# A change to a kernel

A Trainium2 kernel in Tile for eight cores. Each change is traced through the code before it is run; then its result is given, and at the end why.

## The inputs

From the reference program:

~~~python
kernel_name = 'mk_decoder_preln_d1_seqx_r4_0ad0e3'
~~~

The reference program's inputs, by name, type and shape, before any split over the cores:

~~~text
x: bfloat16 [8, 512, 256]
ctx_512: bfloat16 [8, 512, 128]
L0_attn_W_qkv: bfloat16 [768, 256]
L0_attn_b_qkv: bfloat16 [768]
L0_attn_W_out: bfloat16 [256, 256]
L0_attn_b_out: bfloat16 [256]
L0_xattn_Wk: bfloat16 [256, 256]
L0_xattn_bk: bfloat16 [256]
L0_xattn_Wq: bfloat16 [256, 256]
L0_xattn_bq: bfloat16 [256]
L0_xattn_Wv: bfloat16 [256, 256]
L0_xattn_bv: bfloat16 [256]
L0_xattn_Wck: bfloat16 [128, 256]
L0_xattn_bck: bfloat16 [256]
L0_xattn_Wcq: bfloat16 [256, 256]
L0_xattn_bcq: bfloat16 [256]
L0_xattn_Wcv: bfloat16 [128, 256]
L0_xattn_bcv: bfloat16 [256]
L0_xattn_Wp: bfloat16 [256, 256]
L0_xattn_bp: bfloat16 [256]
L0_ffn_Wg: bfloat16 [256, 16]
L0_ffn_w1: bfloat16 [16, 256, 1024]
L0_ffn_w2: bfloat16 [16, 1024, 256]
~~~

## The kernel

This version passes the check below. Parts that the changes do not touch are left out, as marked.

~~~python
import numpy as np
import ml_dtypes
import concourse.bass as bass
import concourse.tile as tile
from concourse import mybir
from concourse.libnrt import PhysicalAddress, get_dma_mask_from_physical, logical_to_physical_core_id
F32 = mybir.dt.float32
F16 = mybir.dt.float16
BF = mybir.dt.bfloat16
I32 = mybir.dt.int32
ALU = mybir.AluOpType
ACTF = mybir.ActivationFunctionType
AX = mybir.AxisListType
PSUM = bass.MemoryType.PSUM
NH = 16
BLK = 64
NOV = 7
NSLOT = NH * BLK + NOV * BLK
NPAIR = 12
CAP = 256
NRES = 13
LO, HI = 1e-30, 1e30
def input_shard_spec():
    ax = ("core_a", "core_b", "hbm")
    return {"x": (ax, None, None), "ctx_512": (ax, None, None)}
def _constants():
    p = np.arange(128)
    rot = np.zeros((128, 256), np.float32)
    for h in range(8):
        for j in range(16):
            rot[h * 16 + j, h * 32 + j] = 1.0
        for i in range(8):
            rot[h * 16 + 2 * i + 1, h * 32 + 16 + 2 * i] = -1.0
            rot[h * 16 + 2 * i, h * 32 + 16 + 2 * i + 1] = 1.0
    dup = np.zeros((128, 128), np.float32)
    for r in range(4):
        for j in range(16):
            for a in (0, 16):
                for b in (0, 16):
                    dup[r * 32 + a + j, r * 32 + b + j] = 1.0
    ident = np.eye(128, dtype=np.float32)
    upper = (p[:, None] < p[None, :]).astype(np.float32)
    ones = np.ones((128, 128), np.float32)
    theta = (1.0 / np.float32(10000.0) ** (np.arange(8, dtype=np.float32) / 8)).astype(np.float32)
    fr = np.arange(512, dtype=np.float32)[:, None] * theta[None, :]
    cs = np.zeros((128, 512), np.float32)
    for r in range(4):
        for j in range(16):
            cs[r * 32 + j] = np.cos(fr[:, j // 2])
            cs[r * 32 + 16 + j] = np.sin(fr[:, j // 2])
    b16a = np.concatenate([ident, rot], 1).astype(ml_dtypes.bfloat16)
    b16b = np.concatenate([upper, ones], 1).astype(ml_dtypes.bfloat16)
    h16 = np.concatenate([ident, dup], 1).astype(np.float16)
    mask4 = (p[:, None] // 32 == np.arange(16)[None, :] % 4).astype(np.float32)
    par = (p[:, None] // 16 % 2 == np.arange(2)[None, :]).astype(np.float32)
    mask8 = (p[:, None] // 16 == np.arange(16)[None, :] % 8).astype(np.float32)
    pidx = p[:, None] + 128.0 * np.arange(NPAIR)[None, :] + 1.0
    e64 = np.broadcast_to(np.arange(16) * float(BLK) + 1.0, (128, 16))
    eidx = np.broadcast_to(np.arange(16) + 100.0, (128, 16))
    thr = np.broadcast_to(np.arange(1, 4) * float(BLK), (128, 3))
    kk = np.broadcast_to(np.arange(NOV) * 1.0, (128, NOV))
    one16 = np.ones((128, 16))
    parts = (("ident", ident), ("pidx", pidx), ("e64", e64), ("eidx", eidx), ("thr", thr), ("kk", kk), ("one16", one16), ("ones", ones), ("mask8", mask8), ("mask4", mask4), ("par", par))
    f32 = np.concatenate([a for _, a in parts], 1).astype(np.float32)
    offs = {}
    o = 0
    for n, a in parts:
        offs[n] = (o, o + a.shape[1])
        o += a.shape[1]
    lower = (np.arange(8)[None, :] < np.arange(8)[:, None]).astype(np.float32)
    return b16a, b16b, h16, cs, np.ascontiguousarray(f32), offs, lower
def kernel(tc, ins, outs):
    nc = tc.nc
    out = outs[0]
    V, S, G, T = nc.vector, nc.scalar, nc.gpsimd, nc.tensor
# ... lines 76 to 81 left out
    d_low = nc.inline_tensor(lower_np, name="cst_low")
    pid = nc.sync.partition_id()
    W = lambda n: ins["L0_attn_" + n]
    X = lambda n: ins["L0_xattn_" + n]
    w1d, w2d, wgd = ins["L0_ffn_w1"], ins["L0_ffn_w2"], ins["L0_ffn_Wg"]
    import contextlib
    from collections import deque
    es = contextlib.ExitStack()
    with es:
        pool = lambda name, bufs=1, **k: es.enter_context(tc.tile_pool(name=name, bufs=bufs, **k))
        per = pool("per")
        wp = pool("ffnw")
        x2 = per.tile([128, 4, 256], F32, name="x2")
        xn3 = per.tile([128, 4, 256], F16, name="xn3")
        ohb = per.tile([128, 4, 16], BF, name="ohb")
        gate = per.tile([128, 4], F32, name="gate")
        lg3 = per.tile([128, 16], F32, name="lg3")
        st3 = per.tile([128, 4], F32, name="st3")
        lall = per.tile([128, 12, 16], F32, name="lall")
        cf = per.tile([128, f32_np.shape[1]], F32, name="cf")
        cba = per.tile([128, 384], BF, name="cba")
        cbb = per.tile([128, 256], BF, name="cbb")
        iota_h = per.tile([128, NSLOT], F16, name="iota_h")
        ch = per.tile([128, h16_np.shape[1]], F16, name="ch")
        low = per.tile([1, 8], F32, name="low")
        mhalf = per.tile([128, 4], F32, name="mhalf")
        cfs = lambda n: cf[:, fo[n][0]:fo[n][1]]
        ident_b, rot_b, upper_b, ones_b = cba[:, 0:128], cba[:, 128:384], cbb[:, 0:128], cbb[:, 128:256]
        ident_h, dup_h = ch[:, 0:128], ch[:, 128:256]
        w1s = wp.tile([128, NRES, 2, 1024], BF, name="w1s")
        w2s = wp.tile([128, NRES, 8, 256], BF, name="w2s")
        def attention_phase():
            at = contextlib.ExitStack()
            with at:
                ap_ = at.enter_context(tc.tile_pool(name="att", bufs=1))
                wk = at.enter_context(tc.tile_pool(name="wk", bufs=2))
                pp = at.enter_context(tc.tile_pool(name="pp", bufs=6))
                psS = at.enter_context(tc.tile_pool(name="psS", bufs=2, space=PSUM))
                psA = at.enter_context(tc.tile_pool(name="psA", bufs=2, space=PSUM))
                psM = at.enter_context(tc.tile_pool(name="psM", bufs=2, space=PSUM))
                _phase(ap_, wk, pp, psS, psA, psM)
        def _phase(ap_, wk, pp, psS, psA, psM):
            ET = mybir.EngineType
# ... lines 125 to 128 left out
            def mm_ps(shape, dt=F32):
                return psM.tile(shape, dt, name="mm", tag="mm")
            x_bf = ap_.tile([128, 4, 256], BF, name="x_bf", tag="sx")
            nc.sync.dma_start(out=x_bf[:], in_=ins["x"][0].rearrange("(t p) d -> p t d", p=128))
            nc.sync.dma_start(out=cba[:], in_=d_b16a[:, :])
            wqkv = ap_.tile([128, 6, 256], BF, name="wqkv", tag="sh3")
            nc.scalar.dma_start(out=wqkv[:], in_=W("W_qkv")[:, :].rearrange("(r p) d -> p r d", p=128))
            cs = ap_.tile([128, 512], F32, name="cs", tag="cs")
            nc.scalar.dma_start(out=cs[:], in_=d_cs[:, :])
            nc.sync.dma_start(out=ch[:], in_=d_h16[:, :])
            bv6 = ap_.tile([6, 128], BF, name="bv6", tag="bv6")
            nc.sync.dma_start(out=bv6[:], in_=W("b_qkv")[:].rearrange("(r p) -> r p", p=128))
            bias_bc = ap_.tile([128, 5, 256], BF, name="bias_bc")
            for i, ap in enumerate((W("b_qkv")[512:768], W("b_out")[:])):
                nc.sync.dma_start(out=bias_bc[:, i, :], in_=ap.partition_broadcast(128))
            wout = ap_.tile([128, 2, 256], BF, name="wout", tag="wout")
            nc.sync.dma_start(out=wout[:], in_=W("W_out")[:, :].rearrange("(r p) d -> p r d", p=128))
            ctx_bf = ap_.tile([128, 4, 128], BF, name="ctx_bf", tag="ctx_bf")
            nc.sync.dma_start(out=ctx_bf[:], in_=ins["ctx_512"][0].rearrange("(t p) d -> p t d", p=128))
            bv8 = ap_.tile([8, 128], BF, name="bv8")
# ... lines 149 to 151 left out
            for n in ("Wck", "Wcv", "Wcq", "Wk", "Wq", "Wv", "Wp"):
                k = 1 if n in ("Wck", "Wcv") else 2
                xw[n] = ap_.tile([128, k, 256], BF, name="x" + n)
# ... lines 155 to 159 left out
            wg_b = ap_.tile([128, 2, 16], BF, name="wg_b")
# ... lines 161 to 167 left out
            def ln_stats(src, mv):
                st = wk.tile([128, 6], F32, name="st")
                V.bn_stats(st[:], src)
                V.bn_aggr(mv, st[:])
            def ln_rstd(var, n):
                rs = wk.tile([128, n], F32, name="rs%d" % n)
                G.tensor_scalar_add(rs[:], var, 1e-5)
                rinst[0] = G.tensor_tensor(rs[:], rs[:], mhalf[:, 0:n], op=ALU.pow)
                return rs
            def evac(eng, dst, src):
                if eng is S:
                    S.copy(dst, src)
                else:
                    V.tensor_copy(dst, src)
            def transpose_to(dst, src, ident, dt, eng):
                ps = mm_ps([128, 2, 128], dt)
                for kt in range(2):
                    T.transpose(ps[:, kt, :], src[:, kt * 128:(kt + 1) * 128], ident)
                evac(eng, dst, ps[:])
            qbds = [ap_.tile([128, 16, 128], F16, name="qbd%d" % i) for i in range(3)]
            kT1 = ap_.tile([128, 4, 512], F16, name="kT1")
            qT1 = ap_.tile([128, 4, 512], F16, name="qT1")
            V1 = ap_.tile([128, 4, 16, 17], F16, name="V1")
            wqkT = ap_.tile([128, 2, 2, 512], F16, name="wqkT", tag="sh4a")
            xvT = ap_.tile([128, 2, 768], F16, name="xvT", tag="sh4b")
            xnT = xvT[:, :, 0:512]
            wvT = xvT[:, :, 512:768]
            woT = ap_.tile([128, 2, 256], F16, name="woT")
            x1 = ap_.tile([128, 4, 256], F32, name="x1")
# ... lines 197 to 200 left out
            def warm(n, cols=512):
                for _ in range(n):
                    T.matmul(dps[:, 0:cols], lhsT=qbds[1][:, 0, :], rhs=qbds[1][:, 1:1 + cols // 128, :], start=True, stop=True)
            dps = psA.tile([128, 512], F32, name="av", tag="av")
# ... lines 205 to 207 left out
            mv4 = ap_.tile([128, 4, 2], F32, name="mv4")
            rs4 = []
            for h in range(2):
                sts = [wk.tile([128, 6], F32, name="st") for _ in range(2)]
# ... lines 212 to 215 left out
                rs = wk.tile([128, 2], F32, name="rs2")
# ... lines 217 to 221 left out
            pst = psA.tile([128, 4, 2, 128], F16, name="av", tag="av")
            def xnorm(t):
                V.tensor_scalar(xns[:, t, :], x_bf[:, t, :], mv4[:, t, 0:1], rs4[t // 2][:, t % 2:t % 2 + 1], op0=ALU.subtract, op1=ALU.mult)
            wps = [psS.tile([128, 2, 2, 256], F32, name="s", tag="s") for _ in range(2)]
            def wrot(which, r):
                for kt in range(2):
                    T.matmul(wps[which][:, r, kt], lhsT=wqkv[:, 2 * which + r, kt * 128:(kt + 1) * 128], rhs=rot_b, start=True, stop=True)
            def wevac(eng, which, r):
                evac(eng, wqkT[:, which, :, r * 256:(r + 1) * 256], wps[which][:, r])
            def xnt(h, eng):
                for t in (2 * h, 2 * h + 1):
                    for kt in range(2):
                        T.transpose(pst[:, t, kt, :], xns[:, t, kt * 128:(kt + 1) * 128], ident_h)
                evac(eng, xnT[:, :, h * 256:(h + 1) * 256].rearrange("p k (t q) -> p k t q", t=2), pst[:, 2 * h:2 * h + 2].rearrange("p t k q -> p k t q"))
# ... lines 236 to 243 left out
            bcol = ap_.tile([128, 6], BF, name="bcol")
# ... lines 245 to 252 left out
            bext = ap_.tile([128, 2, 4], F32, name="bext")
            S.copy(bext[:], bext_ps[:])
            xnt(1, V)
            G.memset(qbds[2][:], 0.0)
            def wtrans(dst, src, base, eng):
                ps = mm_ps([128, 2, 256], BF)
                for kt in range(2):
                    for r in range(2):
                        T.transpose(ps[:, kt, r * 128:(r + 1) * 128], src[:, base + r, kt * 128:(kt + 1) * 128], ident_b)
                evac(eng, dst, ps[:])
            qas = {}
            def projq(g, c0, c1):
                ps = mm_ps([128, c1 - c0])
                for kt in range(2):
                    T.matmul(ps[:], lhsT=wqkT[:, 0, kt, g * 128:(g + 1) * 128], rhs=xnT[:, kt, c0:c1], start=kt == 0, stop=kt == 1)
                qas[g] = wk.tile([128, 512], F16, name="qa")
                V.scalar_tensor_tensor(qas[g][:, c0:c1], ps[:], bext[:, 0, g:g + 1], cs[:, c0:c1], op0=ALU.add, op1=ALU.mult)
            def projk(g):
                ps = mm_ps([128, 512])
                for kt in range(2):
                    T.matmul(ps[:], lhsT=wqkT[:, 1, kt, g * 128:(g + 1) * 128], rhs=xnT[:, kt, :], start=kt == 0, stop=kt == 1)
                V.scalar_tensor_tensor(kT1[:, g, :], ps[:], bext[:, 1, g:g + 1], cs[:], op0=ALU.add, op1=ALU.mult)
            def dupq(g, c0, c1):
                ps = mm_ps([128, c1 - c0])
                T.matmul(ps[:], lhsT=dup_h, rhs=qas[g][:, c0:c1], start=True, stop=True)
                S.copy(qT1[:, g, c0:c1], ps[:])
            def projv1(t):
                ps = mm_ps([128, 256])
                for kt in range(2):
                    T.matmul(ps[:], lhsT=xnT[:, kt, t * 128:(t + 1) * 128], rhs=wvT[:, kt, :], start=kt == 0, stop=kt == 1)
                V.tensor_tensor(V1[:, t, :, 0:16], hv(ps[:]), bview(0), op=ALU.add)
            def build1(t, buf, g=None, G_=None):
                b4 = buf[:].rearrange("p (G r a) q -> p G r a q", r=4, a=2)
                for r in range(4):
                    rows = slice(32 * r, 32 * r + 32)
                    if g is not None:
                        V.tensor_copy(b4[rows, g // 2, r, g % 2, :], qT1[rows, g, t * 128:(t + 1) * 128])
                    elif G_ is not None:
                        V.tensor_copy(b4[rows, G_, r, :, :], qT1[rows, 2 * G_:2 * G_ + 2, t * 128:(t + 1) * 128])
                    else:
                        V.tensor_copy(b4[rows, :, r, :, :], qT1[rows, :, t * 128:(t + 1) * 128].rearrange("p (G a) q -> p G a q", a=2))
            def build2(qT, t, buf):
                b4 = buf[:].rearrange("p (G r a) q -> p G r a q", r=4, a=2)
                for r in range(4):
                    rows = slice(32 * r, 32 * r + 32)
                    V.tensor_copy(b4[rows, :, r, :, :], qT[rows, :, :, t * 128:(t + 1) * 128])
# ... lines 299 to 301 left out
            def step(ent):
                try:
                    d = next(ent[0])
                    ent[1] = clock[0] + (1 if d is None else d)
                except StopIteration:
                    bg.remove(ent)
            def add_bg(gen, delay=1, key=None):
                bg.append([gen, clock[0] + delay, key])
            def pump():
                clock[0] += 1
                for ent in bg:
                    if ent[1] <= clock[0]:
                        step(ent)
                        return
            def require(key):
                while key not in done:
                    step(([e for e in bg if e[2] == key] or bg)[0])
            def scores(kT, qbd, hpg, causal, t, banks):
                ps = psS.tile([128, 2, 4, 128], F32, name="s", tag="s")
# ... lines 321 to 326 left out
                P = pp.tile([128, 2, 4, 128], BF, name="P", tag="P")
# ... lines 328 to 330 left out
                return P
            def av(P, Vx, acc, banks, first, last):
                for b, (h0, g, k) in enumerate(banks):
                    for r in range(4):
                        T.matmul(acc[:, h0 + r, :], lhsT=P[:, b, r, :], rhs=Vx[:, k, h0 + r, :], start=first and b == 0 and r == 0, stop=last and b == len(banks) - 1 and r == 3, skip_group_check=True)
            pend = []
            def flush(now):
                while True:
                    due = [e for e in pend if e[0] <= now]
                    if not due:
                        return
                    e = min(due, key=lambda x: x[0])
                    pend.remove(e)
                    e[1]()
            def attention(kT, qbd, Vx, t, hpg, causal, idx, finish, hook, pre, lag=2):
                acc = psA.tile([128, 16, 17], F32, name="av", tag="av")
# ... lines 347 to 352 left out
                for i, banks in enumerate(us):
                    pre(i)
                    P = scores(kT, qbd, hpg, causal, t, banks)
                    flush(clock[0])
                    def go(P=P, banks=banks):
                        issued[0] += 1
                        av(P, Vx, acc, banks, issued[0] == 1, issued[0] == len(us))
                        if issued[0] == len(us):
                            add_bg(finish(acc, idx), 3, "xp%d" % idx)
# ... lines 362 to 365 left out
            def normalise(acc, idx, dst):
                rec = wk.tile([128, 16, 1], F32, name="rec")
                V.reciprocal(rec[:], acc[:, :, 16:17])
                V.tensor_copy(lall[:, idx, :], acc[:, :, 16])
                V.tensor_tensor(dst, acc[:, :, 0:16], rec[:].to_broadcast([128, 16, 16]), op=ALU.mult)
            def out_proj(o, w, dst, res):
                oT = wk.tile([128, 2, 128], F16, name="oT")
                transpose_to(oT[:], o, ident_h, F16, V)
                yield 2
                ps = mm_ps([128, 256])
                for kt in range(2):
                    T.matmul(ps[:], lhsT=oT[:, kt, :], rhs=w[:, kt, :], start=kt == 0, stop=kt == 1)
                V.tensor_tensor(dst, ps[:], res, op=ALU.add)
            kTc = ap_.tile([128, 2, 512], F16, name="kTc")
            V2 = ap_.tile([128, 4, 16, 17], F16, name="V2", tag="sh3")
            VC = ap_.tile([128, 4, 16, 17], F16, name="VC", tag="sx")
            b8 = ap_.tile([128, 8], F32, name="b8")
            bm = ap_.tile([128, 2, 8], F32, name="bm")
# ... lines 384 to 397 left out
            def context():
                cT = ap_.tile([128, 4, 128], BF, name="cT")
# ... lines 400 to 416 left out
            kT2 = ap_.tile([128, 2, 512], F16, name="kT2")
            qT2 = ap_.tile([128, 2, 2, 512], F16, name="qT2", tag="sh4a")
            qTc = ap_.tile([128, 2, 2, 512], F16, name="qTc", tag="sh4b")
            x1b = x2
            def tl(a, t):
                return a[:, t] if isinstance(t, int) else a[:, bass.ds(t, 1)].squeeze(1)
            def tok(t):
                return slice(t * 128, (t + 1) * 128) if isinstance(t, int) else bass.ds(t * 128, 128)
            def xproj(t):
                mv = wk.tile([128, 2], F32, name="mv")
                ln_stats(tl(x1, t), mv[:])
                rs = ln_rstd(mv[:, 1:2], 1)
                xn = wk.tile([128, 256], F16, name="xn")
# ... lines 430 to 432 left out
                xT = wk.tile([128, 2, 128], F16, name="xT")
# ... lines 434 to 452 left out
            def finish1(t):
                def f(acc, idx):
                    o = wk.tile([128, 256], F16, name="o")
                    normalise(acc, idx, hv(o[:]))
                    def g():
                        yield from out_proj(o[:], woT, x1[:, t, :], xb[:, t, :])
                        yield from xproj(t)
                    return g()
                return f
            wg32 = ap_.tile([128, 2, 16], F32, name="wg32")
            wgc = ap_.tile([128, 2, 16], F32, name="wgc")
            wpg = ap_.tile([128, 3, 2, 16], BF, name="wpg")
            def gate_weights():
# ... lines 466 to 475 left out
                wpT = ap_.tile([128, 2, 256], F32, name="wpT", tag="cs")
# ... lines 477 to 482 left out
                res = ap_.tile([128, 2, 16], F32, name="wpres")
# ... lines 484 to 488 left out
            def gate_tail(t, lg, nm, mv, rs):
                V.tensor_scalar(tl(xn3, t), tl(x2, t), mv, rs, op0=ALU.subtract, op1=ALU.mult)
                nr = wk.tile([128, 1], F32, name="nr")
                V.tensor_tensor(nr[:], nm, rs, op=ALU.mult)
                ex = wk.tile([128, 16], F32, name="ex")
                sm = wk.tile([128, 1], F32, name="sm")
                S.activation(ex[:], lg, ACTF.Exp, bias=nr[:], scale=rs, accum_out=sm[:])
                V.reciprocal((gate[:, t:t + 1] if isinstance(t, int) else gate[:, bass.ds(t, 1)]), sm[:])
            def gating(t, lg_t=None, st_t=None):
                xfT = wk.tile([128, 2, 128], F32, name="xfT")
                src = tl(x2, t)
                if not isinstance(t, int):
                    held = wk.tile([128, 256], F32, name="ok")
# ... lines 502 to 504 left out
                if lg_t is None:
                    lg_t = wk.tile([128, 16], F32, name="lg")
                    st_t = wk.tile([128, 4], F32, name="st4")
# ... lines 508 to 517 left out
                eq = wk.tile([128, 16], F32, name="eq")
                V.tensor_scalar(eq[:], lg, nm, 0.0, op0=ALU.add, op1=ALU.is_ge)
                V.scalar_tensor_tensor(eq[:], eq[:], -100.0, cfs("eidx"), op0=ALU.mult, op1=ALU.add)
                mi = wk.tile([128, 1], F32, name="mi")
# ... lines 522 to 526 left out
            def finishk(t):
                def f(acc, idx):
                    if t == 3:
                        o = wk.tile([128, 256], F16, name="y")
                        normalise(acc, idx, hv(o[:]))
                        return early(o)
                    ok_[t] = wk.tile([128, 256], F32, name="ok")
                    normalise(acc, idx, hv(ok_[t][:]))
                    return iter(())
                return f
            def check_sums(src, n):
                ok = wk.tile([128, n, 16], F32, name="ok%d" % n)
                V.tensor_scalar(ok[:], src, LO, None, op0=ALU.is_ge)
                V.scalar_tensor_tensor(ok[:], src, HI, ok[:], op0=ALU.is_le, op1=ALU.mult)
                okm = wk.tile([128, 1], F32, name="okm%d" % n)
                V.tensor_reduce(okm[:], ok[:], axis=AX.XY, op=ALU.min)
                return okm
            def early_logits():
                xfT = wk.tile([128, 2, 128], F32, name="xfT")
                transpose_to(xfT[:], x1b[:, 3, :], cfs("ident"), F32, V)
                yield 2
                ps = mm_ps([128, 16])
                for kt in range(2):
                    T.matmul(ps[:], lhsT=xfT[:, kt, :], rhs=wgc[:, kt, :], start=kt == 0, stop=kt == 1)
                lgpre = wk.tile([128, 16], F32, name="lg")
                V.tensor_copy(lgpre[:], ps[:])
                ok_["pre"] = lgpre
            def add_logits(oT, stop):
                for kt in range(2):
                    for i in range(3):
                        T.matmul(ok_["lg"][:], lhsT=oT[:, kt, :], rhs=wpg[:, i, kt, :], start=False, stop=stop and kt == 1 and i == 2, skip_group_check=True)
            def early(o):
                ok_["okm"] = check_sums(lall[:, 0:11, :], 11)
                oT = wk.tile([128, 2, 128], F16, name="oT")
                transpose_to(oT[:], o[:], ident_h, F16, V)
                yield 2
                lgp = psA.tile([128, 16], F32, name="av", tag="av")
# ... lines 564 to 570 left out
            def finishc(t):
                def f(acc, idx):
# ... lines 573 to 575 left out
                    oc = wk.tile([128, 256], F32, name="oc")
                    normalise(acc, idx, hv(oc[:]))
                    y = wk.tile([128, 256], F16, name="y")
                    V.tensor_tensor(y[:], ok_[t][:], oc[:], op=ALU.add)
                    def g():
                        yield from out_proj(y[:], xw["Wp"], x2[:, t, :], x1b[:, t, :])
                        yield 2
                        yield from gating(t)
# ... lines 584 to 589 left out
            def prep(j):
                if j >= len(seq):
                    return
                kind, t = seq[j]
                bufs[j] = qbds[j % 3]
                if kind == "a":
                    build1(t, bufs[j])
                else:
                    require("xp%d" % t)
                    if kind == "c" and t == 0:
                        require("ctx")
                    build2(qTc if kind == "c" else qT2, t, bufs[j])
            bufs[0] = qbds[0]
            bufs[1] = qbds[1]
            def first(g):
                dupq(g, 0, 128)
                build1(0, bufs[0], g)
            def rest(g):
                projq(g, 128, 512)
                dupq(g, 128, 512)
# ... lines 610 to 619 left out
            def group(g):
                projq(g, 0, 128)
                projk(g)
                first(g)
# ... lines 624 to 637 left out
            def pre(j):
                def f(i):
                    for g in steps.get((j, i), ()):
                        g()
                return f
# ... lines 643 to 651 left out
            with tc.manual_schedule(engines={ET.DVE}):
# ... lines 653 to 656 left out
                dum = psS.tile([128, 512], F32, name="s", tag="s")
                def warm(n):
                    for _ in range(n):
                        T.matmul(dum[:], lhsT=w1s[:, 0, 0, 0:128], rhs=w1s[:, 0, 0, 0:512], start=True, stop=True)
                okm_a = ok_["okm"]
                rec = wk.tile([128, 16, 1], F32, name="rec")
                V.reciprocal(rec[:], acc[:, :, 16:17])
                y = wk.tile([128, 256], F16, name="y")
                V.tensor_tensor(hv(y[:]), acc[:, :, 0:16], rec[:].to_broadcast([128, 16, 16]), op=ALU.mult)
                warm(3)
                oT = wk.tile([128, 2, 128], F16, name="oT")
# ... lines 668 to 685 left out
                eq = wk.tile([128, 16], F32, name="eq")
                V.tensor_scalar(eq[:], lgp[:], nm, 0.0, op0=ALU.add, op1=ALU.is_ge)
                bad = wk.tile([1, 1], I32, name="bad")
# ... lines 689 to 691 left out
                mi = wk.tile([128, 1], F32, name="mi")
# ... lines 693 to 696 left out
            def exact_heads(sp, t, kT, qT, Vx, sh, mask, madd, dst):
                with tc.For_i(0, 16) as h:
                    g = bass.ds((h >> sh).with_bounds(min_val=0, max_val=(16 >> sh) - 1), 1)
                    q = (qT[:, g, tok(t)] if sh == 2 else qT[:, g, bass.ds((h & 1).with_bounds(min_val=0, max_val=1), 1), tok(t)].squeeze(1)).squeeze(1)
                    qm = ap_.tile([128, 128], F16, name="qm", tag="bv6")
# ... lines 702 to 705 left out
                    if madd is not None:
                        src = ap_.tile([128, 512], F32, name="sc", tag="cs")
                        V.tensor_tensor(src[:], sp_[:], madd[:, bass.ds(384 - t * 128, 512)], op=ALU.add)
                    nm = sp.tile([128, 1], F32, name="snm")
                    V.tensor_reduce(nm[:], src[:], axis=AX.X, op=ALU.max, negate=True)
                    S.mul(nm[:], nm[:], 0.25)
                    P = pp.tile([128, 512], F16, name="sP", tag="P")
                    S.activation(P[:], src[:], ACTF.Exp, scale=0.25, bias=nm[:])
                    pt = psS.tile([128, 4, 128], F16, name="s", tag="s")
                    for k in range(4):
                        T.transpose(pt[:, k, :], P[:, k * 128:(k + 1) * 128], ident_h)
                    PT = pp.tile([128, 4, 128], F16, name="sPT", tag="P")
                    S.copy(PT[:], pt[:])
                    acc = psA.tile([128, 17], F32, name="av", tag="av")
                    for k in range(4):
                        T.matmul(acc[:], lhsT=PT[:, k, :], rhs=Vx[:, k, bass.ds(h, 1), :].squeeze(1), start=k == 0, stop=k == 3)
                    rec = sp.tile([128, 1], F32, name="srec")
                    V.reciprocal(rec[:], acc[:, 16:17])
                    V.tensor_scalar(dst[:, bass.ds(h, 1), :].squeeze(1), acc[:, 0:16], rec[:], None, op0=ALU.mult)
            with tc.If(rbad != 0):
                with tc.tile_pool(name="safe", bufs=1) as sp:
                    for t in range(4):
                        xr = wk.tile([128, 256], BF, name="xr", tag="xn")
                        nc.sync.dma_start(out=xr[:], in_=ins["x"][0, t * 128:(t + 1) * 128, :])
                        G.tensor_tensor(x1[:, t, :], xr[:], bias_bc[:, 1, :], op=ALU.add)
                    madd = sp.tile([128, 896], BF, name="madd")
                    G.memset(madd[:], 0.0)
                    G.affine_select(out=madd[:], in_=madd[:], pattern=[[-1, 896]], compare_op=ALU.is_ge, fill=-1.0e30, base=384, channel_multiplier=1)
                    so = ap_.tile([128, 16, 16], F16, name="so", tag="wout")
                    so2 = ap_.tile([128, 16, 16], F16, name="so2", tag="ctx_bf")
# ... lines 736 to 742 left out
                    with tc.For_i(0, 4) as t:
                        exact_heads(sp, t, kT2, qT2, V2, 3, cfs("mask8"), madd, so)
                        exact_heads(sp, t, kTc, qTc, VC, 3, cfs("mask8"), None, so2)
                        y = wk.tile([128, 256], F16, name="y")
# ... lines 747 to 754 left out
        with contextlib.ExitStack() as mo:
            tw = dict(reuse_waits="tile")
            mp = mo.enter_context(tc.tile_pool(name="moe", bufs=1, **tw))
            m2 = mo.enter_context(tc.tile_pool(name="moe2", bufs=2, **tw))
            ovp = mo.enter_context(tc.tile_pool(name="ovp", bufs=4, **tw))
            psR = mo.enter_context(tc.tile_pool(name="psR", bufs=2, space=PSUM, **tw))
            psH = mo.enter_context(tc.tile_pool(name="psH", bufs=2, space=PSUM, **tw))
            psO = mo.enter_context(tc.tile_pool(name="psO", bufs=1, space=PSUM, **tw))
            nlate = NH - NRES
            late = mp.tile([128, nlate, 2, 2048], BF, name="late", tag="lr")
            lates = [late[:, i] for i in range(nlate)]
            def load_late():
                G.memset(late[:, :, :, 0:1], 0.0)
                for i in range(nlate):
                    nc.sync.dma_start(out=lates[i][:, 0, :].rearrange("p (k f) -> p k f", k=2), in_=w1d[NRES + i].rearrange("(k p) f -> p k f", p=128))
                    nc.sync.dma_start(out=lates[i][:, 1, :].rearrange("p (k f) -> p k f", k=8), in_=w2d[NRES + i].rearrange("(k p) f -> p k f", p=128))
            rk = psR.tile([128, 5, 16], F32, name="rk", tag="r")
            rks = mp.tile([128, 5, 16], F32, name="rks")
            rank4, cnt = rks[:, 0:4, :], rks[:, 4, :]
            bc = lambda a: a.unsqueeze(1).to_broadcast([128, 4, 16])
            slotS = mp.tile([128, 4], F32, name="slotS")
            nr = mp.tile([128, 1], F32, name="nr3")
            nm3 = st3[:, 0:1]
            stq = mp.tile([128, 4], F32, name="stq")
            rs3, mv3, nb = stq[:, 0:1], stq[:, 1:3], stq[:, 3:4]
            def token_slots():
                T.matmul(rk[:, 0:4, :], lhsT=upper_b, rhs=ohb[:], start=True, stop=False, skip_group_check=True)
                for u in range(4):
                    T.matmul(rk[:, u + 1:5, :], lhsT=ones_b, rhs=ohb[:, u:u + 1, :].to_broadcast([128, 4 - u, 16]), start=False, stop=u == 3, skip_group_check=True)
                dum = psH.tile([128, 512], F32, name="hp", tag="hp")
                T.matmul(dum[:], lhsT=cfs("ident"), rhs=x2[:, 0:2, :], start=True, stop=True)
                st = mp.tile([128, 6], F32, name="st")
                V.bn_stats(st[:], x2[:, 3, :])
                S.copy(rks[:], rk[:])
                lt = mp.tile([128, 4, 16], F32, name="lt")
                rke = mp.tile([128, 4, 16], F32, name="rke")
                V.scalar_tensor_tensor(lt[:], rk[:, 0:4, :], float(BLK), ohb[:], op0=ALU.is_lt, op1=ALU.mult)
                V.bn_aggr(mv3, st[:])
                V.tensor_tensor(rke[:], rk[:, 0:4, :], bc(cfs("e64")), op=ALU.add)
                G.tensor_scalar_add(rs3, mv3[:, 1:2], 1e-5)
                G.tensor_tensor(rs3, rs3, mhalf[:, 0:1], op=ALU.pow)
                V.tensor_tensor(lt[:], lt[:], rke[:], op=ALU.mult)
                V.tensor_reduce(slotS[:], lt[:], axis=AX.X, op=ALU.add)
                G.tensor_scalar(nb, mv3[:, 0:1], -1.0, rs3, op0=ALU.mult, op1=ALU.mult)
                S.activation(xn3[:, 3, :], x2[:, 3, :], ACTF.Identity, bias=nb, scale=rs3)
                G.tensor_tensor(nr[:], nm3, rs3, op=ALU.mult)
            allc = mp.tile([1, 8, 16], F32, name="allc")
            groups = [list(range(8))]
            def exchange_counts():
                with tc.collective(replica_groups=groups, shared_outs=[allc[:]], sems=1) as cc:
                    cc.remote_dma_broadcast_einops(allc[:], rks[0:1, 4, :], remote_sem=cc.sems[0], repeat="R p f -> S p R f")
                    cc.wait_inc(cc.sems[0], 16, acquire=[allc[:]])
            XT = mp.tile([128, 2, NSLOT], F16, name="XT")
            onehs = [mp.tile([128, 4, 512], BF, name="oneh%d" % i) for i in range(2)]
            nchunk = [0]
            def onehot(c0, c1, slot):
                oneh = onehs[nchunk[0] % 2]
                nchunk[0] += 1
                for t in range(4):
                    V.tensor_scalar(oneh[:, t, :c1 - c0], iota_h[:, c0:c1], slot[:, t:t + 1], None, op0=ALU.is_equal)
                return oneh
            def dispatch(c0, c1, oneh):
                n = c1 - c0
                for kt in range(2):
                    ps = psR.tile([128, 512], F32, name="d", tag="r")
                    for t in range(4):
                        T.matmul(ps[:, :n], lhsT=xn3[:, t, kt * 128:(kt + 1) * 128], rhs=oneh[:, t, :n], start=t == 0, stop=t == 3)
                    if kt == 0:
                        S.copy(XT[:, kt, c0:c1], ps[:, :n])
                    else:
                        V.tensor_copy(XT[:, kt, c0:c1], ps[:, :n])
            OV0, OV1 = NH * BLK, (NH + 4) * BLK
            ovw = {}
            def load_overflow(k):
                ek = nc.sync.value_load(eki[0:1, k:k + 1], min_val=0, max_val=15)
                a = ovp.tile([128, 2, 1024], BF, name="ov1")
                b = ovp.tile([128, 8, 256], BF, name="ov2")
                nc.sync.dma_start(out=a[:], in_=w1d[bass.ds(ek, 1)].rearrange("o (k p) f -> p (o k) f", p=128))
                nc.sync.dma_start(out=b[:], in_=w2d[bass.ds(ek, 1)].rearrange("o (k p) f -> p (o k) f", p=128))
                ovw[k] = (a, b)
            def slot_cols(slot, name, eng):
                sbc = mp.tile([128, 4, 128], F16, name="sbc" + name)
                eng.tensor_copy(sbc[:], slot[:].unsqueeze(2).to_broadcast([128, 4, 128]))
                return sbc
            def slot_rows(sbc, name):
                ps = psR.tile([128, 4, 128], F32, name="sr", tag="r")
                for t in range(4):
                    T.matmul(ps[:, t, :], lhsT=sbc[:, t, :], rhs=ident_h, start=True, stop=True)
                srow = mp.tile([128, 512], F16, name="srow" + name)
                S.copy(srow[:], ps[:].rearrange("p a b -> p (a b)"))
                return srow
            base = mp.tile([128, 16], F32, name="base")
            valid = mp.tile([128, 4, 16], F32, name="valid")
            gv = mp.tile([128, 4], F32, name="gv")
            eki = mp.tile([128, NOV + 1], I32, name="eki")
            slotO = mp.tile([128, 4], F32, name="slotO")
            srows = {}
            def earlier_counts():
                base1 = mp.tile([1, 8, 16], F32, name="base1")
                V.tensor_tensor(base1[:], allc[:], low[:].unsqueeze(2).to_broadcast([1, 8, 16]), op=ALU.mult)
                psb = psR.tile([128, 8, 16], F32, name="pb", tag="r")
                T.matmul(psb[:], lhsT=cfs("ones")[0:1, :], rhs=base1[:], start=True, stop=True)
                V.tensor_reduce(base[:], psb[:].rearrange("p c e -> p e c"), axis=AX.X, op=ALU.add)
            def overflow_slots():
                keep = mp.tile([128, 16], F32, name="keep")
                V.tensor_scalar(keep[:], base[:], -1.0, float(CAP), op0=ALU.mult, op1=ALU.add)
                V.tensor_tensor(keep[:], keep[:], cnt, op=ALU.min)
                t3 = mp.tile([128, 16, 3], F32, name="t3")
                V.tensor_tensor(t3[:], keep[:].unsqueeze(2).to_broadcast([128, 16, 3]), cfs("thr").unsqueeze(1).to_broadcast([128, 16, 3]), op=ALU.is_gt)
                nb = mp.tile([128, 16], F32, name="nb")
                V.tensor_reduce(nb[:], t3[:], axis=AX.X, op=ALU.add)
                inc = mp.tile([128, 16], F32, name="inc")
                V.tensor_tensor_scan(inc[:], cfs("one16"), nb[:], 0.0, op0=ALU.mult, op1=ALU.add)
                k7 = mp.tile([128, NOV, 16], F32, name="k7")
                V.tensor_tensor(k7[:], inc[:].unsqueeze(1).to_broadcast([128, NOV, 16]), cfs("kk").unsqueeze(2).to_broadcast([128, NOV, 16]), op=ALU.is_le)
                ekf = mp.tile([128, NOV + 1], F32, name="ekf")
                V.tensor_reduce(ekf[:, 0:NOV], k7[:], axis=AX.X, op=ALU.add)
                V.tensor_copy(ekf[:, NOV:], inc[:, 15:16])
                V.tensor_scalar_min(eki[:], ekf[:], 15.0)
                for k in range(4):
                    load_overflow(k)
                dd = mp.tile([128, 16], F32, name="dd")
                V.tensor_tensor(dd[:], inc[:], nb[:], op=ALU.subtract)
                V.tensor_scalar(dd[:], dd[:], float(BLK), float(NH * BLK - BLK + 1), op0=ALU.mult, op1=ALU.add)
                gr = mp.tile([128, 4, 16], F32, name="gr")
                V.tensor_tensor(gr[:], rank4, bc(base[:]), op=ALU.add)
                V.scalar_tensor_tensor(valid[:], gr[:], float(CAP), ohb[:], op0=ALU.is_lt, op1=ALU.mult)
                V.scalar_tensor_tensor(gr[:], rank4, float(BLK), valid[:], op0=ALU.is_ge, op1=ALU.mult)
                so = mp.tile([128, 4, 16], F32, name="so")
                V.tensor_tensor(so[:], rank4, bc(dd[:]), op=ALU.add)
                V.tensor_tensor(so[:], so[:], gr[:], op=ALU.mult)
                V.tensor_reduce(slotO[:], so[:], axis=AX.X, op=ALU.add)
                V.tensor_reduce(gv[:], valid[:], axis=AX.X, op=ALU.add)
                V.tensor_tensor(gv[:], gv[:], gate[:], op=ALU.mult)
            def overflow_dispatch():
                srows[1] = slot_rows(slot_cols(slotO, "O", V), "O")
                dispatch(OV0, OV1, onehot(OV0, OV1, slotO))
            def first_rows():
                srows[0] = slot_rows(sbc, "S")
                earlier_counts()
            accs = [psO.tile([128, 2, 256], F32, name="acc%d" % i) for i in range(2)]
            def wts(blk):
                if NRES <= blk < NH:
                    l = lates[blk - NRES]
                    return l[:, 0, :].rearrange("p (k f) -> p k f", k=2), l[:, 1, :].rearrange("p (k f) -> p k f", k=8)
                if blk < NH:
                    return w1s[:, blk], w2s[:, blk]
                return ovw[blk - NH]
            def hidden(p):
                blks = [b for b in (2 * p, 2 * p + 1) if b < NH + NOV]
                hT = m2.tile([128, 8, 2, BLK], BF, name="hT")
                hp = psH.tile([128, 8, 2, BLK], F32, name="hp", tag="hp")
                for j, blk in enumerate(blks):
                    a, _ = wts(blk)
                    for ft in range(8):
                        for kt in range(2):
                            T.matmul(hp[:, ft, j, :], lhsT=a[:, kt, ft * 128:(ft + 1) * 128], rhs=XT[:, kt, blk * BLK:(blk + 1) * BLK], start=kt == 0, stop=kt == 1)
                nb_ = len(blks)
                S.activation(hT[:, :, 0:nb_, :], hp[:, :, 0:nb_, :], ACTF.Relu)
                return blks, hT
            def second(p, blks, hT):
                yp = psR.tile([128, 256], F32, name="yp", tag="r")
                for ft in range(8):
                    for j, blk in enumerate(blks):
                        _, b = wts(blk)
                        T.matmul(yp[j * 64:(j + 1) * 64, :], lhsT=hT[:, ft, j, :], rhs=b[:, ft, :], start=ft == 0, stop=ft == 7)
                rows = 64 * len(blks)
                y = m2.tile([128, 256], BF, name="ysb")
                V.tensor_copy(y[:rows], yp[:rows])
                gm = m2.tile([128, 512], BF, name="gm")
                V.tensor_scalar(gm[:], srows[int(p >= NH // 2)][:], cfs("pidx")[:, p:p + 1], None, op0=ALU.is_equal)
                return rows, y, gm
            def combine(p, rows, y, gm, last):
                for t in range(4):
                    T.matmul(accs[t // 2][:, t % 2, :], lhsT=gm[:rows, t * 128:(t + 1) * 128], rhs=y[:rows], start=p == 0 and t % 2 == 0, stop=last, skip_group_check=True)
            def run(ps_, last, hooks={}):
                st1 = st2 = None
                for p in list(ps_) + [None, None]:
                    if p in hooks:
                        hooks[p]()
                    nxt = (p,) + hidden(p) if p is not None else None
                    n2 = (st1[0],) + second(*st1) if st1 else None
                    if st2:
                        combine(*st2, last=last == st2[0])
                    st1, st2 = nxt, n2
            with tc.manual_schedule(engines={mybir.EngineType.DVE, mybir.EngineType.Activation}):
                token_slots()
                exchange_counts()
                sbc = slot_cols(slotS, "S", G)
                load_late()
                oh = [onehot(0, 512, slotS), onehot(512, 1024, slotS)]
                dispatch(0, 512, oh[0])
                sm = mp.tile([128, 1], F32, name="sm3")
                ex = mp.tile([128, 16], F32, name="ex3")
                S.activation(ex[:], lg3[:], ACTF.Exp, bias=nr[:], scale=rs3, accum_out=sm[:])
                dispatch(512, 1024, oh[1])
                V.reciprocal(gate[:, 3:4], sm[:])
            run(range(10), None, {1: first_rows, 2: overflow_slots, 4: overflow_dispatch})
            pe_order.close()
            nov = nc.values_load(eki[0:1, NOV:NOV + 1], min_val=0, max_val=15)
            with tc.If(nov > 4):
                for k in range(4, NOV):
                    load_overflow(k)
                dispatch(OV1, NSLOT, onehot(OV1, NSLOT, slotO))
                run(range(10, NPAIR), NPAIR - 1)
            osb = mp.tile([128, 4, 256], BF, name="osb")
            for t in range(4):
                V.scalar_tensor_tensor(osb[:, t, :], accs[t // 2][:, t % 2, :], gv[:, t:t + 1], x2[:, t, :], op0=ALU.mult, op1=ALU.add)
            recv = mp.tile([128, 8, 4, 256], BF, name="recv", tag="lr")
            with tc.collective(replica_groups=groups, shared_outs=[recv[:]], sems=1) as cc:
                for arm in tc.SwitchCoreId([mybir.EngineType.Pool]):
                    rank_ = arm.logical % 8
                    l0 = arm.logical - rank_
                    node = arm.pa.node_id
                    ph = lambda l: logical_to_physical_core_id(l, node)
                    me = arm.pa.phys
                    if rank_ == 0:
                        cc.wait_entry_barrier(synchronizes=[recv[:]])
                        tot = 0
                        for r in range(1, 8):
                            tot += bin(get_dma_mask_from_physical(ph(l0 + r), me)).count("1")
                        cc.wait_inc(cc.sems[0], tot, acquire=[recv[:]])
                    else:
                        dst = PhysicalAddress.from_phys(ph(l0), node_id=node)
                        cc.remote_dma(recv[:, rank_], osb[:], remote_sem=cc.sems[0], pid=dst.pnc, routing_id=dst.rid, dma_engine_mask=get_dma_mask_from_physical(me, ph(l0)))
            od = out[:, :, :].rearrange("b (t p) d -> p b t d", p=128)
            with tc.If(pid == 0):
                nc.sync.dma_start(out=od[:, 0], in_=osb[:])
                nc.sync.dma_start(out=od[:, 1:8].rearrange("p b t d -> p (b t) d"), in_=recv[:, 1:8].rearrange("p b t d -> p (b t) d"))
~~~

## The check

Each version is built for the chip and then run in the instruction-level simulator with its race detector on. The run must end, and the outputs must be finite and agree with the reference within bounds. A version can fail by a data race, a semaphore race, a deadlock, NaN or inf, wrong values, a read of memory that it has not written, or a refusal by the build. The simulator fills memory that was never written with NaN and refuses most reads of bytes that still belong to an earlier tile. Tile gives a tile its slot at its first write; tiles of one tag take their slots in the order in which the code first writes them, while other ready work may be reordered; a deadlock over slots is found when the kernel is built. The race detector takes semaphore waits and drains, with what follows from them, as order. Queue order serves between TensorE's matmuls and transposes, except in the row-tile case below; on another engine it does not order a compute instruction's write after an earlier compute instruction's read, whatever the distance. It also counts as data races, when nothing orders them, two engines on one PSUM bank and 32-partition quadrant, reads included; two matmuls from different row tiles of one tiling mode into one bank and quadrant; and two Pool instructions in which different Q7 cores both read or both write the same 16 partitions, the cores being counted from each operand's start partition. A wait on an engine's compute instruction covers its earlier compute instructions. Most reads of SBUF or PSUM bytes last written under another tensor's name are refused, padding included.

## Change 1, to the kernel above

~~~diff
--- before.py
+++ after.py
@@ -55,6 +55,8 @@
     par = (p[:, None] // 16 % 2 == np.arange(2)[None, :]).astype(np.float32)
     mask8 = (p[:, None] // 16 == np.arange(16)[None, :] % 8).astype(np.float32)
     pidx = p[:, None] + 128.0 * np.arange(NPAIR)[None, :] + 1.0
+    pidx[:, NPAIR - 2:] = p[:, None] + 64.0 * np.arange(NH + 4, NH + 6)[None, :] + 1.0
+    pidx = np.concatenate([pidx, p[:, None] + 64.0 * (NH + 6) + 1.0], 1)
     e64 = np.broadcast_to(np.arange(16) * float(BLK) + 1.0, (128, 16))
     eidx = np.broadcast_to(np.arange(16) + 100.0, (128, 16))
     thr = np.broadcast_to(np.arange(1, 4) * float(BLK), (128, 3))
@@ -901,7 +903,7 @@
                     return w1s[:, blk], w2s[:, blk]
                 return ovw[blk - NH]
             def hidden(p):
-                blks = [b for b in (2 * p, 2 * p + 1) if b < NH + NOV]
+                blks = [2 * p, 2 * p + 1]
                 hT = m2.tile([128, 8, 2, BLK], BF, name="hT")
                 hp = psH.tile([128, 8, 2, BLK], F32, name="hp", tag="hp")
                 for j, blk in enumerate(blks):
@@ -924,19 +926,52 @@
                 gm = m2.tile([128, 512], BF, name="gm")
                 V.tensor_scalar(gm[:], srows[int(p >= NH // 2)][:], cfs("pidx")[:, p:p + 1], None, op0=ALU.is_equal)
                 return rows, y, gm
-            def combine(p, rows, y, gm, last):
+            def combine(p, rows, y, gm, last=False):
                 for t in range(4):
                     T.matmul(accs[t // 2][:, t % 2, :], lhsT=gm[:rows, t * 128:(t + 1) * 128], rhs=y[:rows], start=p == 0 and t % 2 == 0, stop=last, skip_group_check=True)
-            def run(ps_, last, hooks={}):
+            def run(ps_, hooks={}):
                 st1 = st2 = None
-                for p in list(ps_) + [None, None]:
+                for p in list(ps_) + [None]:
                     if p in hooks:
                         hooks[p]()
                     nxt = (p,) + hidden(p) if p is not None else None
                     n2 = (st1[0],) + second(*st1) if st1 else None
                     if st2:
-                        combine(*st2, last=last == st2[0])
+                        combine(*st2)
                     st1, st2 = nxt, n2
+                return st2
+            def single(i):
+                k = i + 4
+                c = bass.ds(i * BLK + OV1, BLK)
+                ek = nc.sync.value_load(eki[0:1, bass.ds(k, 1)], min_val=0, max_val=15)
+                a = ovp.tile([128, 2, 1024], BF, name="ov1")
+                b = ovp.tile([128, 8, 256], BF, name="ov2")
+                nc.sync.dma_start(out=a[:], in_=w1d[bass.ds(ek, 1)].rearrange("o (k p) f -> p (o k) f", p=128))
+                nc.sync.dma_start(out=b[:], in_=w2d[bass.ds(ek, 1)].rearrange("o (k p) f -> p (o k) f", p=128))
+                oneh = onehs[0]
+                for t in range(4):
+                    V.tensor_scalar(oneh[:, t, 0:BLK], iota_h[:, c], slotO[:, t:t + 1], None, op0=ALU.is_equal)
+                hp = psH.tile([128, 8, 2, BLK], F32, name="hp", tag="hp")
+                for kt in range(2):
+                    for t in range(4):
+                        T.matmul(hp[:, 0, kt, :], lhsT=xn3[:, t, kt * 128:(kt + 1) * 128], rhs=oneh[:, t, 0:BLK], start=t == 0, stop=t == 3)
+                xk = m2.tile([128, 2, BLK], F16, name="gm", tag="gm")
+                V.tensor_copy(xk[:], hp[:, 0])
+                hp = psH.tile([128, 8, BLK], F32, name="hp", tag="hp")
+                for ft in range(8):
+                    for kt in range(2):
+                        T.matmul(hp[:, ft, :], lhsT=a[:, kt, ft * 128:(ft + 1) * 128], rhs=xk[:, kt, :], start=kt == 0, stop=kt == 1)
+                hT = m2.tile([128, 8, BLK], BF, name="hT", tag="hT")
+                S.activation(hT[:], hp[:], ACTF.Relu)
+                yp = psH.tile([BLK, 256], F32, name="hp", tag="hp")
+                for ft in range(8):
+                    T.matmul(yp[:], lhsT=hT[:, ft, :], rhs=b[:, ft, :], start=ft == 0, stop=ft == 7)
+                y = m2.tile([BLK, 256], BF, name="hT", tag="hT")
+                V.tensor_copy(y[:], yp[:])
+                gm = m2.tile([128, 512], BF, name="gm", tag="gm")
+                V.tensor_scalar(gm[:], srows[1][:], cfs("pidx")[:, bass.ds(i + (NPAIR - 2), 1)], None, op0=ALU.is_equal)
+                for t in range(4):
+                    T.matmul(accs[t // 2][:, t % 2, :], lhsT=gm[0:BLK, t * 128:(t + 1) * 128], rhs=y[:], start=False, stop=False, skip_group_check=True)
             with tc.manual_schedule(engines={mybir.EngineType.DVE, mybir.EngineType.Activation}):
                 token_slots()
                 exchange_counts()
@@ -949,19 +984,20 @@
                 S.activation(ex[:], lg3[:], ACTF.Exp, bias=nr[:], scale=rs3, accum_out=sm[:])
                 dispatch(512, 1024, oh[1])
                 V.reciprocal(gate[:, 3:4], sm[:])
-            run(range(10), None, {1: first_rows, 2: overflow_slots, 4: overflow_dispatch})
+            st = run(range(9), {1: first_rows, 2: overflow_slots, 4: overflow_dispatch})
+            nov = nc.values_load(eki[0:1, NOV:NOV + 1], min_val=0, max_val=15)
+            with tc.If(nov > 2):
+                combine(9, *second(9, *hidden(9)))
+                with tc.If(nov > 4):
+                    with tc.For_i(0, NOV - 4) as i:
+                        single(i)
+            combine(*st, last=True)
             pe_order.close()
-            nov = nc.values_load(eki[0:1, NOV:NOV + 1], min_val=0, max_val=15)
-            with tc.If(nov > 4):
-                for k in range(4, NOV):
-                    load_overflow(k)
-                dispatch(OV1, NSLOT, onehot(OV1, NSLOT, slotO))
-                run(range(10, NPAIR), NPAIR - 1)
             osb = mp.tile([128, 4, 256], BF, name="osb")
             for t in range(4):
                 V.scalar_tensor_tensor(osb[:, t, :], accs[t // 2][:, t % 2, :], gv[:, t:t + 1], x2[:, t, :], op0=ALU.mult, op1=ALU.add)
-            recv = mp.tile([128, 8, 4, 256], BF, name="recv", tag="lr")
-            with tc.collective(replica_groups=groups, shared_outs=[recv[:]], sems=1) as cc:
+            recv = mp.tile([128, 4, 8, 256], BF, name="recv", tag="lr")
+            with tc.collective(replica_groups=groups, shared_outs=[recv[:]], sems=4) as cc:
                 for arm in tc.SwitchCoreId([mybir.EngineType.Pool]):
                     rank_ = arm.logical % 8
                     l0 = arm.logical - rank_
@@ -973,11 +1009,14 @@
                         tot = 0
                         for r in range(1, 8):
                             tot += bin(get_dma_mask_from_physical(ph(l0 + r), me)).count("1")
-                        cc.wait_inc(cc.sems[0], tot, acquire=[recv[:]])
+                        for t in range(4):
+                            cc.wait_inc(cc.sems[t], tot, acquire=[recv[:, t]])
                     else:
                         dst = PhysicalAddress.from_phys(ph(l0), node_id=node)
-                        cc.remote_dma(recv[:, rank_], osb[:], remote_sem=cc.sems[0], pid=dst.pnc, routing_id=dst.rid, dma_engine_mask=get_dma_mask_from_physical(me, ph(l0)))
+                        for t in range(4):
+                            cc.remote_dma(recv[:, t, rank_], osb[:, t], remote_sem=cc.sems[t], pid=dst.pnc, routing_id=dst.rid, dma_engine_mask=get_dma_mask_from_physical(me, ph(l0)))
             od = out[:, :, :].rearrange("b (t p) d -> p b t d", p=128)
             with tc.If(pid == 0):
                 nc.sync.dma_start(out=od[:, 0], in_=osb[:])
-                nc.sync.dma_start(out=od[:, 1:8].rearrange("p b t d -> p (b t) d"), in_=recv[:, 1:8].rearrange("p b t d -> p (b t) d"))
+                for t in range(4):
+                    nc.sync.dma_start(out=od[:, 1:8, t], in_=recv[:, t, 1:8])
~~~

### Trace

1. Hunks in order.
 - `_constants`: `pidx` columns 10 and 11 rewritten and a column 12 added; `cf` grows from 360 to 361 columns.
 - `hidden`: the block filter is dropped.
 - `combine`/`run`: `last` defaults to False; one trailing `None` instead of two; `st2` is returned.
 - `single(i)`: new; uses tags `ov1`, `ov2`, `hp`, `gm`, `hT`, plus `onehs[0]`, `accs`, and indices k = i+4 and column i+10.
 - Main path: `run(range(9), ...)`, an If on `nov > 2`, a nested If on `nov > 4` with `For_i(0, 3)`, the last combine after it, `pe_order.close()` later.
 - Collective: `recv` becomes [128, 4, 8, 256], four semaphores, four remote DMAs per sender, four waits.
 - Output: four DMAs from `recv`.

2. `pidx`. Column 10 is p + 64*20 + 1 = p + 1281, as before. Column 11 becomes p + 1345 and column 12 p + 1409. The new `concatenate` happens before `parts`, so `offs` is recomputed from `a.shape[1]`. Columns 0 to 9 are unchanged. `single` reads column `i + (NPAIR - 2)`: 10, 11, 12 for blocks 20, 21, 22, all within 13 columns. Rows 64 to 127 of such a column point into the next block, but only `gm[0:BLK]` feeds the matmul, so no slot counts twice.

3. Is there space? `cf` goes from 1440 to 1444 bytes, padded 1472. Per-partition bytes: the `per` tiles 13440, `w1s` and `w2s` 106496, `late` 24576, `ovp` 4*(4096+4096) = 32768. The larger MoE tiles are XT 5888, oneh 8192, hT 4096, ysb 1024, gm 2048, sbc 2048, srow 2048, osb 2048, and the small ones sum to about 3936. The total is near 208608 against about 208 KiB, which the Trainium skill's SBUF page gives as usable. `single` opens no new tag, and each of its tiles is no larger than its tag's slot. The attention sum cannot be formed from the printed lines; its growth is 32 bytes. PSUM: psR 2 banks, psH 2*2, psO 2, total 8, unchanged.

4. `run(range(9))` by hand. p=0: hidden 0. p=1: hooks, hidden 1, second 0, so st2 = pair 0. p=2: hidden 2, second 1, combine 0 with `start` True at t=0 and t=2. p=8: hidden 8, second 7, combine 6. None: second 8, combine 7, st2 = pair 8, returned as (8, rows, y, gm). `combine(*st, last=True)` matches that signature. Pairs 0 to 8 are each combined once, and pair 0 still clears the accumulator banks. The hooks 1, 2 and 4 all lie inside range(9).

5. Is skipping pair 9 right when nov ≤ 2? Overflow slots begin at 1025, and `dd` gives 64 per block, so nov blocks occupy 16 to 15+nov. Blocks 18 and 19 are used only if nov > 2, and block 20 onward only if nov > 4. Both tests fit. With nov = 5 the loop still runs 3 trips. For k = 5 and 6, `eki` is clamped to 15, a loadable expert, and no `slotO` matches, so zero columns arise: `oneh` zero, relu of 0, y zero. No uninitialised data enters.

6. Slots of tag `gm` (2 buffers). Pair 8's `gm` stays live across the If, since `combine(*st, last=True)` comes later. Pair 7's is released after combine 7, which precedes the If. Pair 9's `gm` takes the free slot and its combine is in the same block. In `single`, `xk` takes that slot, its last readers are the 16 hidden matmuls, and only then is `gm` written. Does `gm` wait on something behind it? Its write needs `xk` released; those matmuls need `hp` and `a` only, all earlier in code order. Slots come from a free pool, so pair 8's slot is not demanded. No cycle.

7. The other tags. `hT`: pair 9's is read out by `second`, then `hT` and `y` occupy both slots. `hp`: three tiles per trip on 2 slots; `yp` follows the copy of the first `hp` into `xk`. `ov1`/`ov2`: four slots hold blocks 16 to 19; blocks 16 and 17 finish with second 8 before the If, so `a` and `b` find a slot. The back edge of `For_i` is a full barrier by default, so later trips reuse them.

8. Operands of `single`. `iota_h[:, c]` spans 1280+64i to at most 1472 = NSLOT. `eki[0:1, bass.ds(k, 1)]` reaches 6 of 8 columns. `hp[:, 0, kt, :]` is [128, 64] and both kt groups sit in one bank, but kt=0 ends before kt=1 starts; `first_mm` clears bits, not data, per the Trainium skill's PSUM page, so the finished sum survives. `xk` is F16 beside BF weights, the types `XT` and `w1s` already have. `yp` is [64, 256] from `hT[:, ft, :]` [128, 64]. Only VectorE and ScalarE evacuate PSUM, both into SBUF.

9. Accumulation across the branch: pair 9 and `single` use `start=False`, in banks whose bits pair 0 and its neighbour set, so they add. K=64 at rows 0 to 63 against K=128: all are in TensorE queue order, with row tile start 0, so no second row tile of one mode appears. The `osb` reads come after the last combine.

10. `onehs[0]` was last read by `dispatch(OV0, OV1, ...)` (third call, index 2%2 = 0). The new write goes to columns 0 to 63 of the same tile, which Tile orders against those matmuls. All 64 read columns are written for each t on each trip.

11. `pe_order` now stays open over the Ifs and the loop. Its opening is among left-out lines, so its effect on branch blocks is not settled here; the code order of TensorE itself contains no cycle (step 6).

12. Collective. A sender issues, for t = 0..3, `recv[:, t, rank_]` [128, 256] from `osb[:, t]` with `cc.sems[t]`. Each semaphore gets one DMA from each of 7 senders, its increments equal to the mask's bit count, summed in `tot`. Could one DMA's increments satisfy another's wait? Separate semaphores close that, as the Trainium skill's DMA page advises one per in-flight slot. The four `acquire=[recv[:, t]]` together cover all of `recv`. `wait_entry_barrier(synchronizes=[recv[:]])` remains ahead of the waits. `late` and `recv` still share tag `lr`; `late` is last read in pair 7, and 16384 bytes fit in 24576.

13. Output: `od[:, 1:8, t]` is [128, 7, 256] and so is `recv[:, t, 1:8]`; index r goes to batch r for each token tile. Rank 0's row in `recv` is unwritten and unread.

14. Weighing: no certain fault was found. The riskiest new access is `xk` and `gm` in one free slot while pair 8's `gm` is held; it closes because `xk` is last read by the matmuls with `rhs=xk[:, kt, :]` before `gm` is written. The remaining doubts are a slot deadlock or a build refusal from nested control flow under `pe_order`. The forecast is a pass.

Verdict before the run: it passes the check (chance of passing: 77 in 100).

### Result

The version deadlocked.

~~~text
concourse.bass_interp.DeadlockException: Deadlock detected!
Tile gm_3215 (needed by I-3160, BassTileConditionalBlock from kernel.py::989) is waiting for a slot of tag 'gm' (without tag= or offset=, a tile's tag is its name) of pool 'moe2' (bufs=2); only 1 of that tag's slots is held (by gm_3140), but this control-flow block can't start until as many are free as its body uses.
If the tiles on a line above must be live at the same time, raise bufs= for their tag or give some of them another tag.
Core 0, ins I-3298, InstMatmult from kernel.py::931 deadlocked waiting for instruction I-3160, BassTileConditionalBlock from kernel.py::989 to start in instruction I-3298
Core 0, ins I-3298, InstMatmult from kernel.py::931 deadlocked waiting for instruction I-3217, InstMatmult from kernel.py::931 to start in instruction I-3298
Core 0, ins I-3298, InstMatmult from kernel.py::931 deadlocked waiting for instruction I-3295, InstMatmult from kernel.py::974 to start in instruction I-3298
Core 0, ins I-3298, InstMatmult from kernel.py::931 deadlocked waiting for instruction I-3218, InstMatmult from kernel.py::931 to start in instruction I-3298
Core 0, ins I-3298, InstMatmult from kernel.py::931 deadlocked waiting for instruction I-3294, InstMatmult from kernel.py::974 to start in instruction I-3298
Core 0, ins I-3300, InstMatmult from kernel.py::931 deadlocked waiting for instruction I-3299, InstMatmult from /op
~~~

## Trying a fix

The message names the outer block, I-3160 at line 989: its body's gm_3215 waits on tag `gm` of `moe2`, bufs=2, while gm_3140 holds one slot. `run(range(9), ...)` returns pair 8 uncombined, and `combine(*st, last=True)` stands after `with tc.If(nov > 2)`, so gm_3140 is likely pair 8's mask. The body uses the tag for pair 9's `gm`, for `xk` and for the loop's `gm`, and its demand must be free before it starts. The held slot is freed only by line 931's matmuls, which wait for the block. With bufs=2 and this body, nothing held across the block may therefore occupy this tag. Placing pair 8's mask in tag `oneh1`, whose tile is last read by `dispatch(512, 1024, oh[1])`, keeps the deferred combine and needs no space. `ysb` has one body tile beside one held, so it fits.

~~~diff
--- before.py
+++ after.py
@@ -924,5 +924,8 @@
                 y = m2.tile([128, 256], BF, name="ysb")
                 V.tensor_copy(y[:rows], yp[:rows])
-                gm = m2.tile([128, 512], BF, name="gm")
+                if p == NH // 2:
+                    gm = mp.tile([128, 512], BF, name="gm8", tag="oneh1")
+                else:
+                    gm = m2.tile([128, 512], BF, name="gm")
                 V.tensor_scalar(gm[:], srows[int(p >= NH // 2)][:], cfs("pidx")[:, p:p + 1], None, op0=ALU.is_equal)
                 return rows, y, gm
~~~

Pair 8's mask leaves tag `gm`, and pair 7's is released by its combine before the block, so both slots are free when it starts. The mask takes 1024 bytes in the 4096-byte slot of `oneh1`; the later overflow one-hots use `onehs[0]`. All columns are written before the matmuls read them. The first fault may have hidden another in the nested blocks or in the four semaphores, neither reached so far, but a pass is more likely. Chance of passing: 77 in 100.

The patched version passed the check.

The run confirms that moving pair 8's mask out of tag `gm` lets the block start, and the rest of change 1 passes with it; nothing ran on a chip. For the check the patch cures the fault: the combine of pair 8 stays behind the block. It gives up no printed part of the change; `oneh1` is dead by then. The message does not say which pair gm_3140 belongs to; the printed code gives pair 8, and the pass of a patch that moves that mask alone bears it out.

## Why change 1 failed

The deciding rule comes from the message: a control-flow block whose own tiles of a tag hold no slot yet starts only when as many slots of that tag are free as its whole body uses. The nested If and loop belong to that body, so turns taken inside it cannot draw on a release that stands behind it. The first kernel combined pairs 0 to 9 before its If and held no `gm` across it, which protected these lines.

On a chip. The build stops while the instructions are being ordered, so no program exists and nothing reaches a chip.

The trace in hindsight. Step 6 found the right tag and the held tile, then went wrong with "Slots come from a free pool, so pair 8's slot is not demanded." It ran `xk` and `gm` as straight-line code in which one slot is used in turn. It assumed, without checking, that a conditional block may start with one slot free and recycle it inside.

The language rule that an If schedules everything inside as one discrete unit does not settle that; the message does. Step 7 counted `hT` the same way, "occupy both slots"; that tag is safe because pair 8's `hT` is finished by `second` before the If, as the patched version's pass bears out.

Step 11's "the code order of TensorE itself contains no cycle (step 6)" falls with step 6: the order of the final combine behind the block is half of the cycle. Step 14 closed the use of one free `gm` slot by the same argument, and kept a slot deadlock only as a remaining doubt that it did not trace to `gm`.

To carry over. When a change holds a pool tile that the body does not use across a Tile control-flow block, count the slots of its tag that the whole body uses, nested blocks included, against the slots left free at entry. Slots are not tiles: this body writes three tiles of tag `gm` in the code, and with both slots free it starts. Turns inside the body do not help if the held tile is released only after the block.
